# Layer-norm variance arithmetic moved from the Vector engine to GpSimd, with new semaphores around it

A Trainium2 kernel in raw Bass, reviewed for correctness before it was run.

## The reference

~~~python
import numpy as np
import jax
import jax.numpy as jnp
def _softmax(x, axis=-1):
    return jax.nn.softmax(x, axis=axis)
def _gelu(x):
    return jax.nn.gelu(x, approximate=True)
def _silu(x):
    return jax.nn.silu(x)
def _sigmoid(x):
    return jax.nn.sigmoid(x)
def _layernorm(x, axis=-1, eps=1e-05):
    m = jnp.mean(x, axis=axis, keepdims=True)
    v = jnp.var(x, axis=axis, keepdims=True)
    return (x - m) / jnp.sqrt(v + eps)
def _scatter_add(tgt, idx, src, axis=0):
    return tgt.at[idx].add(src)
def _segment_sum(src, seg, n):
    return jax.ops.segment_sum(src, seg, n)
kernel_name = 'mk_adj_ffn_d1_adj_r2_c25afa'
def setup_inputs(seed: int=0):
    np.random.seed(seed)
    _w = jnp.asarray
    def _rec_inputs():
        import jax
        import jax.numpy as jnp
        _gk = jax.random.key(seed)
        x = 7.22e-05 + 1 * jax.random.normal(jax.random.fold_in(_gk, 1), (16, 512, 128), jnp.float32)
        _a = jax.random.bernoulli(jax.random.fold_in(_gk, 2), 0.00390625, (512, 512))
        _a = jnp.logical_or(_a, jnp.swapaxes(_a, -1, -2))
        _a = jnp.logical_or(_a, jnp.eye(512, dtype=bool))
        _af = _a.astype(jnp.float32)
        _af = _af * jax.random.uniform(jax.random.fold_in(_gk, 3), (512, 512), jnp.float32, 0.05, 0.000976562)
        adj = _af
        return (x, adj)
    x, adj = _rec_inputs()
    def _L0_gnn_setup():
        import jax, jax.numpy as jnp
        import numpy as np
        N_STEPS = 8
        SPATIAL_SCALE = 1.0
        key = jax.random.key(seed)
        ks = jax.random.split(key, 6)
        B, N, D = (32, 512, 128)
        x = jax.random.normal(ks[0], (B, N, D), dtype=jnp.float32)
        adj_mx = jax.random.uniform(ks[1], (N, N), dtype=jnp.float32) / N
        alpha_train = jnp.ones((N,), dtype=jnp.float32)
        w = jnp.eye(D, dtype=jnp.float32) + 0.01 * jax.random.normal(ks[2], (D, D), dtype=jnp.float32)
        d = jax.random.uniform(ks[3], (D,), dtype=jnp.float32)
        fc_in_w = jax.random.normal(ks[4], (D, D), dtype=jnp.float32) * (1.0 / np.sqrt(D))
        fc_in_b = jnp.zeros((D,), dtype=jnp.float32)
        return {'x': x, 'adj_mx': adj_mx, 'alpha_train': alpha_train, 'w': w, 'd': d, 'fc_in_w': fc_in_w, 'fc_in_b': fc_in_b, 'vt': 0}
    _L0_gnn_all = _L0_gnn_setup()
    _L0_gnn_in = {k: v for k, v in _L0_gnn_all.items() if k in ('alpha_train', 'w', 'd', 'fc_in_w', 'fc_in_b')}
    del _L0_gnn_all
    def _L0_ffn_setup():
        import jax, jax.numpy as jnp
        import numpy as np
        NUM_EXPERTS = 8
        TOP_K = 2
        B, S, D = (8, 4096, 128)
        def _moe(tokens, router_w, w1, b1, w2, b2):
            N = tokens.shape[0]
            E = router_w.shape[0]
            logits = tokens.astype(jnp.float32) @ router_w.astype(jnp.float32).T
            probs = jax.nn.softmax(logits, axis=-1)
            rw, re = jax.lax.top_k(probs, TOP_K)
            if TOP_K > 1:
                rw = rw / jnp.maximum(rw.sum(-1, keepdims=True), 1e-12)
            rw = rw.astype(tokens.dtype)
            combine = jnp.zeros((N, E), tokens.dtype).at[jnp.arange(N)[:, None], re].set(rw)
            out = tokens
            for e in range(E):
                h = jax.nn.gelu(tokens @ w1[e] + b1[e], approximate=False)
                y = h @ w2[e] + b2[e]
                out = out + combine[:, e:e + 1] * y
            return out
        key = jax.random.key(seed)
        ks = jax.random.split(key, 4)
        scale = 1.0 / np.sqrt(D).astype(np.float32)
        return {'input_embeddings': jax.random.normal(ks[0], (B, S, D), jnp.float32), 'router_w': jax.random.normal(ks[1], (NUM_EXPERTS, D), jnp.float32) * scale, 'w1': jax.random.normal(ks[2], (NUM_EXPERTS, D, D), jnp.float32) * scale, 'b1': jnp.zeros((NUM_EXPERTS, D), jnp.float32), 'w2': jax.random.normal(ks[3], (NUM_EXPERTS, D, D), jnp.float32) * scale, 'b2': jnp.zeros((NUM_EXPERTS, D), jnp.float32)}
    _L0_ffn_all = _L0_ffn_setup()
    _L0_ffn_in = {k: v for k, v in _L0_ffn_all.items() if k in ('router_w', 'w1', 'b1', 'w2', 'b2')}
    del _L0_ffn_all
    return {'x': x, 'adj': adj, 'L0_gnn_alpha_train': _L0_gnn_in['alpha_train'], 'L0_gnn_w': _L0_gnn_in['w'], 'L0_gnn_d': _L0_gnn_in['d'], 'L0_gnn_fc_in_w': _L0_gnn_in['fc_in_w'], 'L0_gnn_fc_in_b': _L0_gnn_in['fc_in_b'], 'L0_ffn_router_w': _L0_ffn_in['router_w'], 'L0_ffn_w1': _L0_ffn_in['w1'], 'L0_ffn_b1': _L0_ffn_in['b1'], 'L0_ffn_w2': _L0_ffn_in['w2'], 'L0_ffn_b2': _L0_ffn_in['b2']}
def reference(x, adj, L0_gnn_alpha_train, L0_gnn_w, L0_gnn_d, L0_gnn_fc_in_w, L0_gnn_fc_in_b, L0_ffn_router_w, L0_ffn_w1, L0_ffn_b1, L0_ffn_w2, L0_ffn_b2):
    import jax
    import jax.numpy as jnp
    def _L0_gnn_ref(x, adj_mx, alpha_train, w, d, fc_in_w, fc_in_b, vt):
        import jax, jax.numpy as jnp
        import numpy as np
        N_STEPS = 8
        SPATIAL_SCALE = 1.0
        x0 = jax.lax.stop_gradient(x)
        h = jnp.einsum('bnd,ed->bne', x, fc_in_w) + fc_in_b
        alph = jax.nn.sigmoid(alpha_train)[:, None]
        d_clamped = jnp.clip(d, 0.0, 1.0)
        w_eff = w * d_clamped @ w.T
        dt = jnp.float32(SPATIAL_SCALE / N_STEPS)
        def euler_step(h, _):
            ax = jnp.einsum('nm,bmd->bnd', adj_mx, h)
            f = alph * 0.5 * (ax - h) + h @ w_eff - h + x0
            return (h + dt * f, None)
        h, _ = jax.lax.scan(euler_step, h, None, length=N_STEPS)
        return h
    def _L0_ffn_ref(input_embeddings, router_w, w1, b1, w2, b2):
        import jax, jax.numpy as jnp
        import numpy as np
        NUM_EXPERTS = 8
        TOP_K = 2
        B, S, D = (8, 4096, 128)
        def _moe(tokens, router_w, w1, b1, w2, b2):
            N = tokens.shape[0]
            E = router_w.shape[0]
            logits = tokens.astype(jnp.float32) @ router_w.astype(jnp.float32).T
            probs = jax.nn.softmax(logits, axis=-1)
            rw, re = jax.lax.top_k(probs, TOP_K)
            if TOP_K > 1:
                rw = rw / jnp.maximum(rw.sum(-1, keepdims=True), 1e-12)
            rw = rw.astype(tokens.dtype)
            combine = jnp.zeros((N, E), tokens.dtype).at[jnp.arange(N)[:, None], re].set(rw)
            out = tokens
            for e in range(E):
                h = jax.nn.gelu(tokens @ w1[e] + b1[e], approximate=False)
                y = h @ w2[e] + b2[e]
                out = out + combine[:, e:e + 1] * y
            return out
        b, s, d = input_embeddings.shape
        tokens = input_embeddings.reshape(b * s, d)
        return _moe(tokens, router_w, w1, b1, w2, b2).reshape(b, s, d)
    x = x + _L0_gnn_ref(_layernorm(x, axis=-1), adj, L0_gnn_alpha_train, L0_gnn_w, L0_gnn_d, L0_gnn_fc_in_w, L0_gnn_fc_in_b, 0)
    x = x + _L0_ffn_ref(_layernorm(x, axis=-1), L0_ffn_router_w, L0_ffn_w1, L0_ffn_b1, L0_ffn_w2, L0_ffn_b2)
    return x
_drawn_inputs = setup_inputs
def setup_inputs(seed=0):
    import zlib
    import numpy as np
    out = dict(_drawn_inputs(seed))
    spreads = {'L0_gnn_alpha_train': (1.0, 0.6),
     'L0_gnn_fc_in_b': (0.0, 0.1),
     'L0_ffn_b1': (0.0, 0.446),
     'L0_ffn_b2': (0.0, 0.307)}
    factors = {'adj': 3.03}
    for name, (base, spread) in spreads.items():
        noise = np.random.default_rng([zlib.crc32(name.encode()), seed]).standard_normal(out[name].shape)
        drawn = base * np.exp(spread * noise) if base else spread * noise
        out[name] = jnp.asarray(drawn.astype(out[name].dtype))
    for name, factor in factors.items():
        out[name] = (out[name] * factor).astype(out[name].dtype)
    return out
~~~

## The kernel before

This version passed the check below.

Parts that the change does not touch are left out, as marked.

~~~python
import concourse.bass as bass
from concourse import mybir
from contextlib import ExitStack
from math import comb as binomial
FP32 = mybir.dt.float32
F32R = mybir.dt.float32r
I32 = mybir.dt.int32
ALU = mybir.AluOpType
ACT = mybir.ActivationFunctionType
AX = mybir.AxisListType
P = 128
STEPS = 8
DT = 1.0 / STEPS
EPS = 1e-5
BABY = 3
LAG = 5
RING = 6
def build(nc, x, adj, alpha, w, d, fc_w, fc_b, router_w, w1, b1, w2, b2, comb_rows, x0_rows, out):
    B, N, D = x.shape
    E = router_w.shape[0]
    NT = N // P
    GB = 2
    GROUPS = B // GB
    T = NT * GB
    ITEMS = GB * E
    W = GB * D
    C = 2 * E
    R = 32
    H = N // 2
    K = STEPS + 1
    assert D == P and K == BABY * BABY and N == 512
    ctx = ExitStack()
    with ctx:
        def sb(name, shape, dt=FP32):
            return ctx.enter_context(nc.sbuf_tensor(name, shape, dt))
        def sem(name):
            return ctx.enter_context(nc.semaphore(name))
# ... lines 38 to 43 left out
        LT = sb("LT", [P, BABY, 2, NT, N], F32R)
        M = sb("M", [P, 2, BABY, BABY, D], F32R)
# ... lines 46 to 61 left out
        GT = sb("GT", [P, GB, BABY, 2, N], F32R)
        y1s = GT[:, 1].rearrange("p i s n -> p (i s n)")[:, 0:2 * T * D] \
            .rearrange("p (s t b c) -> p s t b c", s=2, t=NT, b=GB)
        Q = sb("Q", [P, BABY, NT, GB, D])
# ... lines 66 to 69 left out
        SK = scr[:, 0]
        crep = scr[:, 1]
        z = scr[:, 0, 0:T, :].rearrange("p (t b) c -> p t b c", b=GB)
        res = scr[:, 1, 0:T, :].rearrange("p (t b) c -> p t b c", b=GB)
        bn = sb("bn", [P, 2, T, 6])
        mv = sb("mv", [P, 2, 3, T])
        ve = sb("ve", [P, 2, T])
        rstd = sb("rstd", [P, 2, T])
        shift = sb("shift", [P, T])
# ... lines 79 to 110 left out
        bank = [ctx.enter_context(nc.psum_tensor(f"bank{i}", [P, 512], FP32)) for i in range(8)]
# ... lines 112 to 118 left out
        set_own = sem("set_own")
        lnat_summed = sem("lnat_summed")
        lnat_ready, lnat_hi, lnat_lo = sem("lnat_ready"), sem("lnat_hi"), sem("lnat_lo")
        wt_ready, weff_mm = sem("wt_ready"), sem("weff_mm")
        pow_mm, pow_ready = sem("pow_mm"), sem("pow_ready")
        lt_mm, lt_hi, lt_lo = sem("lt_mm"), sem("lt_hi"), sem("lt_lo")
        fr_mm, crep_mm, crep_ready = sem("fr_mm"), sem("crep_mm"), sem("crep_ready")
        m_sum, m_hi, m_lo = sem("m_sum"), sem("m_hi"), sem("m_lo")
        ones_ready, v2_mm, v2_read = sem("ones_ready"), sem("v2_mm"), sem("v2_read")
        wsp_hi = sem("wsp_hi")
        small_ready, b2_zero = sem("small_ready"), sem("b2_zero")
        x_in = [sem(f"x_in{b}") for b in range(GB)]
        xg_copied = sem("xg_copied")
        ln_own = [sem("ln1_own"), sem("ln2_own")]
        ln_ve = [sem("ln1_ve"), sem("ln2_ve")]
        ln_rstd = [sem("ln1_rstd"), sem("ln2_rstd")]
        x0_ready = sem("x0_ready")
        x0_hi, x0_lo = sem("x0_hi"), sem("x0_lo")
        x0t_mm, x0t_hi, x0t_lo = sem("x0t_mm"), sem("x0t_hi"), sem("x0t_lo")
        x0_kept, x0q_in, x0_turned = sem("x0_kept"), sem("x0q_in"), sem("x0_turned")
        gt_mm, gt_hi, gt_lo = sem("gt_mm"), sem("gt_hi"), sem("gt_lo")
        q_mm, q_ready = sem("q_mm"), sem("q_ready")
        y2_hi, y2_lo = sem("y2_hi"), sem("y2_lo")
        y1_mm, y1_add = sem("y1_mm"), sem("y1_add")
        y1_hi, y1_lo = sem("y1_hi"), sem("y1_lo")
        xq_ready = sem("xq_ready")
        h8_mm, x1_add = sem("h8_mm"), sem("x1_add")
        z_ready, res_ready = sem("z_ready"), sem("res_ready")
        zt_mm, zt_hi, zt_lo = sem("zt_mm"), sem("zt_hi"), sem("zt_lo")
        zt_moved = sem("zt_moved")
        lg_mm, rt_own, rt_pre, rt_tanh, comb_ready = (sem(n) for n in ("lg_mm", "rt_own", "rt_pre", "rt_tanh", "comb_ready"))
        rep_mm = sem("rep_mm")
        ct_high = sem("ct_high")
        comb_stored = sem("comb_stored")
        rep_in = [sem(f"rep_in{k}") for k in range(5)]
        up_mm, gelu_done, sc_ready = sem("up_mm"), sem("gelu_done"), sem("sc_ready")
        sc_hi, down_mm = sem("sc_hi"), sem("down_mm")
        sc_lo = sem("sc_lo")
        yt_copied, ot_mm = sem("yt_copied"), sem("ot_mm")
        out_add = sem("out_add")
        out_stored = sem("out_stored")
        LN_OWN = T + 2
        RT_OWN = 17
        MASKED = -3.0e38
        GT_BANK = [2, 3, 0, 1]
        Y1_BANK = [2, 3, 0, 1]
        H8_BANK = [4, 5, 6, 7]
        REP_ITEMS = [0, 2, 6, 8, 14]
        REP_BANK, REP_PE = [3, 7], 6
        Z_SCALE, Z_ITEM = 4, 10
        UP_BANK, SUM_BANK = [4, 5, 6], [0, 1]
        X0_BANK, X0_SETUP = [0, 5], [6, 7]
        CREP_BANK, FR_BANK, V2_BANK = [1, 2, 3], [2, 0, 7], 2
        ZT_FIRST = [7, 6]
        ZT_BANK, OT_BANK, LG_BANK = [7, 3], [2, 6], 7
        x_v = x.rearrange("(g b) (t p) c -> g b p t c", b=GB, p=P)
        out_v = out.rearrange("(g b) (t p) c -> g b p t c", b=GB, p=P)
# ... lines 176 to 187 left out
        def _(sp):
# ... lines 189 to 231 left out
            def expert_weights(h, g=None, more=False):
# ... lines 233 to 238 left out
                if more:
                    keep_x0(g + 1)
                if g is not None:
                    sp.wait_ge(q_ready, T * g + T)
                else:
                    sp.wait_ge(sc_ready, ITEMS * h)
                sp.wait_ge(comb_stored, 64 * h + 64)
                if g is not None:
                    replicate(h, 0, 2, 0, 0)
                    if more:
# ... lines 249 to 251 left out
                replicate(h, 2, 2, 0, 6)
                if g is not None:
                    sp.wait_ge(h8_mm, NT * g + NT)
                replicate(h, 3, 6, 1, 0)
# ... lines 256 to 267 left out
                store(g - 1)
            expert_weights(GROUPS - 1)
            store(GROUPS - 1)
            sp.wait_ge(out_stored, 1 + 32 * GROUPS)
        @block.gpsimd
        def _(pool):
            nc.gpsimd.memset(ident[:, :], 0.0).then_inc(pool_own, 1)
            pool.wait_ge(pool_own, 1)
            nc.gpsimd.affine_select(out=ident[:, :], in_=ident[:, :], compare_op=ALU.not_equal, fill=1.0,
                                    base=0, pattern=[[-1, P]], channel_multiplier=1).then_inc(pool_const, 1)
            nc.gpsimd.iota(rank_i[:, :, :], pattern=[[0, T], [-1, E]], base=E, channel_multiplier=0)
            nc.gpsimd.memset(b2_raw, 0.0).then_inc(b2_zero, 1)
            nc.gpsimd.memset(nhalf[:, :], -0.5).then_inc(pool_own, 1)
            pool.wait_ge(pool_own, 2)
            nc.gpsimd.tensor_copy(rank[:, :, :], rank_i[:, :, :]).then_inc(pool_const, 1)
            def inverse_root(n, g):
                pool.wait_ge(ln_ve[n], g + 1)
                nc.gpsimd.tensor_tensor(rstd[:, n, :], ve[:, n, :], nhalf[:, :], ALU.pow).then_inc(ln_rstd[n], 1)
                if n == 0:
                    pool.wait_ge(ln_rstd[0], 2 * g + 1)
                    nc.gpsimd.tensor_tensor(shift[:, :], mv[:, 0, 0, :], rstd[:, 0, :], ALU.mult).then_inc(ln_rstd[0], 1)
            def residual(h):
                pool.wait_ge(z_ready, GB * h + GB)
                pool.wait_ge(out_add, 1 + GB * h)
                nc.gpsimd.tensor_tensor(res, x1, z, ALU.add).then_inc(res_ready, 1)
            inverse_root(0, 0)
            def iteration(g, first=False, final=False):
                if not first:
                    residual(g - 1)
                if not final:
                    inverse_root(0, g + 1)
                inverse_root(1, g)
            iteration(0, first=True)
            with pool.Fori(1, GROUPS - 1) as g:
                iteration(g)
            iteration(GROUPS - 1, final=True)
            residual(GROUPS - 1)
        @block.scalar
        def _(act):
# ... lines 307 to 310 left out
            def scale_x0(g):
                act.wait_ge(ln_rstd[0], 2 * g + 2)
                for t in range(T):
                    last = nc.scalar.activation(x0[:, t // GB, t % GB, :], xn[:, t // GB, t % GB, :], ACT.Identity,
# ... lines 315 to 320 left out
            def copy_x(g):
                act.wait_ge(x0_ready, g + 1)
                if not (isinstance(g, int) and g == 0):
                    act.wait_ge(xq_ready, g)
                high(xg[:, :, :, :], xn[:, :, :, :]).then_inc(xg_copied, 1)
# ... lines 326 to 391 left out
            def experts(h, g=None, more=False):
                for i in range(ITEMS):
# ... lines 394 to 397 left out
                    nc.scalar.activation(hid[:, i % 2, :], bank[UP_BANK[i % 3]][:, :], ACT.Gelu,
                                         bias=cols[:, B1_COL + e:B1_COL + e + 1]).then_inc(gelu_done, 1)
                    if i == 1 and g is None:
                        copy_comb(h)
                    if i >= 1:
                        item_high(h, i - 1)
                    if i == Z_ITEM + 1 and g is not None:
                        high_z(g, 0)
                    if i == ITEMS - 4:
                        copy_sum(h, 0)
                    if i == Z_ITEM + 2 and g is not None:
                        high_z(g, 1)
                item_high(h, ITEMS - 1)
                if more:
                    high_turned(g + 1)
                copy_sum(h, 1)
                if g is not None and not more:
                    route_tanh(g)
            def iteration(g, first=False, final=False):
                if not first:
                    move_zt(g - 1)
                    high_gt(g, 3, 3)
                for p in range(2):
                    act.wait_ge(q_ready, T * g + NT * (p + 1))
                    high(y2s[:, 0, 2 * p:2 * p + 2], Q[:, 2, 2 * p:2 * p + 2]).then_inc(y2_hi, 1)
                    if p == 0 and not first:
                        copy_comb(g - 1)
                    if p == 0 and not final:
                        scale_x0(g + 1)
                        high_x0(g + 1)
                for t in range(NT):
                    act.wait_ge(y1_add, NT * g + t + 1)
                    high(y1s[:, 0, t], y1[:, t]).then_inc(y1_hi, 1)
                if not final:
                    copy_x(g + 1)
                if first:
# ... lines 434 to 440 left out
                else:
                    experts(g - 1, g, not final)
                    if not final:
                        high_gt(g + 1, 0, 0)
                        route_tanh(g)
                        for k in range(1, 3):
                            high_gt(g + 1, k, k)
            iteration(0, first=True)
            with act.Fori(1, GROUPS - 1) as g:
                iteration(g)
            iteration(GROUPS - 1, final=True)
            move_zt(GROUPS - 1)
            experts(GROUPS - 1)
        @block.vector
        def _(dve):
            v = nc.vector
            def low(dst, src, hi):
                return v.tensor_tensor(dst, src, hi.bitcast(FP32), ALU.subtract)
            def ln_stats(n, g, src, t):
                v.bn_stats(bn[:, n, t, :], src[:, t // GB, t % GB, :]).then_inc(ln_own[n], 1)
            def ln_var(n, g):
                mean_e, mean_o = bn[:, n, :, 1], bn[:, n, :, 4]
                if n == 0 and not (isinstance(g, int) and g == 0):
                    dve.wait_ge(ln_rstd[0], 2 * g)
                dve.wait_ge(ln_own[n], LN_OWN * g + T)
                v.tensor_tensor(mv[:, n, 1, :], mean_e, mean_o, ALU.subtract)
                v.tensor_tensor(mv[:, n, 2, :], bn[:, n, :, 2], bn[:, n, :, 5], ALU.add)
                v.tensor_tensor(mv[:, n, 0, :], mean_e, mean_o, ALU.add).then_inc(ln_own[n], 1)
                dve.wait_ge(ln_own[n], LN_OWN * g + T + 1)
                v.tensor_tensor(mv[:, n, 1, :], mv[:, n, 1, :], mv[:, n, 1, :], ALU.mult)
                v.tensor_scalar(mv[:, n, 0, :], mv[:, n, 0, :], -0.5, None, ALU.mult)
                v.tensor_scalar(mv[:, n, 2, :], mv[:, n, 2, :], 1.0 / D, EPS, ALU.mult, ALU.add).then_inc(ln_own[n], 1)
                dve.wait_ge(ln_own[n], LN_OWN * g + T + 2)
                v.scalar_tensor_tensor(out=ve[:, n, :], in0=mv[:, n, 1, :], scalar=0.25, in1=mv[:, n, 2, :],
                                       op0=ALU.mult, op1=ALU.add).then_inc(ln_ve[n], 1)
            def norm_x_stats(g, b):
                dve.wait_ge(x_in[b], 16 * g + 16)
                for t in range(NT):
                    ln_stats(0, g, xn, t * GB + b)
            def normalise(n, dst, src, t):
                return v.tensor_scalar(dst[:, t // GB, t % GB, :], src[:, t // GB, t % GB, :],
                                       mv[:, n, 0, t:t + 1], rstd[:, n, t:t + 1], ALU.add, ALU.mult)
            def scale_first_x0():
                dve.wait_ge(ln_rstd[0], 1)
                for t in range(T):
                    last = normalise(0, x0, xn, t)
                last.then_inc(x0_ready, 1)
            def scale_z(g, b, half):
                if b == 0 and half == 0:
                    dve.wait_ge(ln_rstd[1], g + 1)
                for t in (2 * half, 2 * half + 1):
                    last = normalise(1, z, x1, GB * t + b)
                if half == 1:
# ... lines 494 to 527 left out
            dve.wait_ge(sig_exp, 1)
            step(v.tensor_scalar(node[:, 1, :], node[:, 0, :], 1.0, None, ALU.add))
            step(v.reciprocal(node[:, 2, :], node[:, 1, :]))
            v.tensor_scalar(node[:, 3, :], node[:, 2, :], DT * 0.5, None, ALU.mult).then_inc(node_ready, 1)
            step(v.tensor_scalar(node[:, 0, :], node[:, 2, :], -DT * 0.5, 1.0 - DT, ALU.mult, ALU.add))
            dve.wait_ge(pool_const, 1)
            def diagonal(t):
                dve.wait_ge(adj_scaled, t + 1)
                diag = Lnat[:, t, t * P:(t + 1) * P]
                v.scalar_tensor_tensor(out=diag, in0=ident[:, :], scalar=node[:, 0, t:t + 1],
                                       in1=diag, op0=ALU.mult, op1=ALU.add).then_inc(lnat_ready, 1)
            def low_natural(t):
                dve.wait_ge(lnat_hi, t + 1)
                low(Lns[:, 1, t], Lnat[:, t, :], Lns[:, 0, t]).then_inc(lnat_lo, 1)
            for t in range(NT):
                diagonal(t)
                if t >= 1:
                    low_natural(t - 1)
            low_natural(NT - 1)
            low_lt(0)
            dve.wait_ge(rows_t, 2)
            dve.wait_ge(w_t, 1)
            v.tensor_copy(cols[:, NT:], bank[1][:, 2 * P:2 * P + E + 2 + E]).then_inc(cols_ready, 1)
            dve.wait_ge(cols_ready, 2)
            step(v.tensor_scalar(dclip[:, :], cols[:, D_COL:D_COL + 1], 0.0, 1.0, ALU.max, ALU.min))
            v.tensor_copy(wT[:, 0, :], bank[1][:, 0:P])
            v.tensor_scalar(wT[:, 1, :], bank[1][:, 0:P], dclip[:, :], None, ALU.mult).then_inc(wt_ready, 1)
            for b in range(GB):
                norm_x_stats(0, b)
            ln_var(0, 0)
            dve.wait_ge(weff_mm, 1)
            v.tensor_scalar(Rp[:, 0, :], bank[1][:, P:2 * P], DT, None, ALU.mult).then_inc(pow_ready, 1)
            low_lt(1, [0])
            v.tensor_scalar(ident_dt, ident[:, :], DT, None, ALU.mult)
            v.tensor_scalar(ones[:, :], ident[:, :], 0.0, 1.0, ALU.mult, ALU.add).then_inc(ones_ready, 1)
            scale_first_x0()
            power_out(1, 2, 1, bank[3])
            low_lt(1, [1])
            for t in range(2):
                v.tensor_reduce(node[:, 4, t:t + 1], Lnat[:, t, :], AX.X, ALU.add)
            power_out(2, 3, 2, bank[3])
            for b in range(GB):
                low_x0(0, b)
            low_lt(1, [2])
            for t in range(2, NT):
                last = v.tensor_reduce(node[:, 4, t:t + 1], Lnat[:, t, :], AX.X, ALU.add)
            last.then_inc(lnat_summed, 1)
            power_out(3, 5, 4, bank[1])
            def sum_powers(i):
                for k in range(STEPS - i):
                    last = v.scalar_tensor_tensor(out=SK[:, k, :], in0=Rp[:, i - 1, :], scalar=DT * binomial(k + i, i),
                                                  in1=ident_dt if i == 1 else SK[:, k, :],
                                                  op0=ALU.mult, op1=ALU.add)
                step(last)
            def evacuate_crep(c):
                dve.wait_ge(crep_mm, c + 1)
                for r in range(BABY):
                    k = STEPS - (BABY * c + r)
                    last = v.tensor_scalar(crep[:, k, :], bank[CREP_BANK[c]][:, r * D:(r + 1) * D],
                                           float(binomial(STEPS, k)), None, ALU.mult)
                last.then_inc(crep_ready, 1)
            dve.wait_ge(pow_ready, 4)
# ... lines 590 to 600 left out
            both = ident[:, 0:2 * R].rearrange("p (k r) -> p k r", r=R)
            v.tensor_tensor(pick[:, :, :], both[:, :, 0:E], both[:, :, E:2 * E], ALU.add)
            v.tensor_reduce(quarters[:, :, :], ident[:, :].rearrange("p (b h r) -> p b h r", b=GB, r=R), AX.X, ALU.add)
            first = P - R
            v.tensor_scalar(rts[:, 0:first], ident[:, 0:first], 0.0, None, ALU.mult)
            v.tensor_scalar(rts[:, first + C:], ident[:, C:], 0.0, None, ALU.mult)
            step(v.tensor_copy(rts[:, first:first + E], cols[:, RT_COL:RT_COL + E]))
            low(rts[:, first + E:first + C], cols[:, RT_COL:RT_COL + E], rts[:, first:first + E])
            for c in range(BABY):
                dve.wait_ge(fr_mm, c + 1)
                for r in range(BABY):
                    k = STEPS - (BABY * c + r)
                    src = bank[FR_BANK[c]][:, r * D:(r + 1) * D]
                    if k == STEPS:
                        last = v.tensor_copy(SK[:, k, :], src)
                    else:
                        last = v.scalar_tensor_tensor(out=SK[:, k, :], in0=src, scalar=float(binomial(STEPS, k)),
                                                      in1=ident_dt if k == STEPS - 1 else SK[:, k, :],
                                                      op0=ALU.mult, op1=ALU.add)
                last.then_inc(m_sum, 1)
                if c == 0:
                    low_lt(2, [0])
                else:
                    low_gt(0, 2 * c - 1, 1 + c)
            for b in range(GB):
                norm_x_stats(1, b)
            ln_var(0, 1)
            dve.wait_ge(m_hi, 1)
            low(M[:, 1], SK.rearrange("p (j i) c -> p j i c", i=BABY), M[:, 0]).then_inc(m_lo, 1)
            low_lt(2, [1])
            def bias_term(i):
                cj = crep.rearrange("p (j i) c -> p j i c", i=BABY)
                for t in range(NT):
                    last = v.scalar_tensor_tensor(out=bias[:, t], in0=cj[:, :, i, :], scalar=node[:, 3 + i, t:t + 1],
                                                  in1=cj[:, :, 0, :] if i == 1 else bias[:, t],
                                                  op0=ALU.mult, op1=ALU.add)
                step(last)
            dve.wait_ge(crep_ready, BABY)
            dve.wait_ge(lnat_summed, 1)
            bias_term(1)
            dve.wait_ge(v2_mm, 1)
            v.tensor_tensor(v2_diag, bank[V2_BANK][:, :].rearrange("p (t c) -> p t c", c=P),
                            ident[:, :].unsqueeze(1).to_broadcast([P, NT, P]), ALU.mult).then_inc(v2_read, 1)
            dve.wait_ge(v2_read, 1)
            step(v.tensor_reduce(node[:, 5, :], v2_diag, AX.X, ALU.add))
            low_lt(2, [2])
            bias_term(2)
# ... lines 648 to 651 left out
            def split_b2():
                dve.wait_ge(b2_in, 16 * 3 * (P // R))
                step(v.tensor_copy(b2_high.bitcast(F32R), b2_raw[:, 1]))
                step(v.tensor_tensor(b2_high, b2_raw[:, 1], b2_high, ALU.subtract))
                step(v.tensor_copy(b2_top.bitcast(F32R), b2_raw[:, 0]))
                step(v.tensor_tensor(b2_top, b2_top, b2_high, ALU.add))
                for b in range(GB):
                    for half in range(2):
                        last = v.tensor_scalar(b2s[:, b, half, :], b2_top, quarters[:, b, half:half + 1], None, ALU.mult)
                last.then_inc(small_ready, 1)
            def per_token(k):
# ... lines 663 to 668 left out
            def route_start(h):
                dve.wait_ge(lg_mm, h + 1)
                routed(h, 1, v.transpose(lgT[:, :, :].rearrange("p t r -> p (t r)"), bank[LG_BANK][:, 0:H]))
                lg = lgT[:, :, 0:C].rearrange("p t (s e) -> p t e s", s=2)
                routed(h, 2, v.tensor_reduce(rt[:, 2], lg, AX.X, ALU.add))
                routed(h, 3, v.tensor_reduce(rm[:, 0, :], rt[:, 2], AX.X, ALU.max))
                routed(h, 4, v.tensor_tensor(rt[:, 0], rt[:, 2], per_token(0), ALU.subtract))
            def route_on(h, part):
                if part == 0:
                    routed(h, 5, v.scalar_tensor_tensor(out=rt[:, 5], in0=rt[:, 0], scalar=0.0, in1=rank[:, :, :],
                                                        op0=ALU.is_equal, op1=ALU.mult))
                    routed(h, 6, v.tensor_reduce(rm[:, 1, :], rt[:, 5], AX.X, ALU.max))
                    routed(h, 7, v.tensor_tensor(rt[:, 3], rt[:, 5], per_token(1), ALU.is_equal))
                    routed(h, 8, v.scalar_tensor_tensor(out=rt[:, 1], in0=rt[:, 3], scalar=MASKED, in1=rt[:, 0],
                                                        op0=ALU.mult, op1=ALU.add))
                    v.tensor_reduce(rm[:, 3, :], rt[:, 1], AX.X, ALU.max).then_inc(rt_pre, 1)
                elif part == 1:
                    dve.wait_ge(rt_pre, h + 1)
                    routed(h, 9, v.tensor_tensor(rt[:, 2], rt[:, 1], per_token(3), ALU.subtract))
                    routed(h, 10, v.scalar_tensor_tensor(out=rt[:, 5], in0=rt[:, 2], scalar=0.0, in1=rank[:, :, :],
                                                        op0=ALU.is_equal, op1=ALU.mult))
                    routed(h, 11, v.tensor_reduce(rm[:, 2, :], rt[:, 5], AX.X, ALU.max))
                    v.tensor_tensor(rt[:, 4], rt[:, 5], per_token(2), ALU.is_equal).then_inc(rt_own, 1)
                elif part == 2:
                    dve.wait_ge(rt_tanh, h + 1)
                    v.tensor_scalar(rm[:, 5, :], rm[:, 4, :], -0.5, 0.5, ALU.mult, ALU.add)
                    routed(h, 13, v.tensor_scalar(rm[:, 6, :], rm[:, 4, :], 0.5, 0.5, ALU.mult, ALU.add))
                    v.tensor_tensor(rt[:, 0], rt[:, 3], per_token(5), ALU.mult)
                    routed(h, 14, v.tensor_tensor(rt[:, 5], rt[:, 4], per_token(6), ALU.mult))
                else:
                    routed(h, 15, v.tensor_tensor(cc[:, :, 3, :], rt[:, 0], rt[:, 5], ALU.add))
                    routed(h, 16, v.tensor_copy(cc[:, :, 0:4:2, :].bitcast(F32R), twice(cc[:, :, 3, :])))
                    routed(h, 17, v.tensor_tensor(cc[:, :, 1, :], cc[:, :, 3, :], cc[:, :, 0, :], ALU.subtract))
                    if not (isinstance(h, int) and h == 0):
                        dve.wait_ge(comb_stored, 64 * h)
                        dve.wait_ge(ct_high, h)
# ... lines 705 to 708 left out
            def add_out(h, b):
# ... lines 710 to 712 left out
                v.tensor_tensor(outs[:, b, :, :], bank[OT_BANK[b]][:, :].rearrange("p (t c) -> p t c", c=D),
                                res[:, :, b, :], ALU.add).then_inc(out_add, 1)
            def scale_item(h, i, by_pe):
                dve.wait_ge(gelu_done, ITEMS * h + i + 1)
                if by_pe:
                    dve.wait_ge(rep_mm, i + 1)
                elif i in REP_ITEMS:
                    dve.wait_ge(rep_in[REP_ITEMS.index(i)], 16 * h + 16)
                if i >= 3:
                    wait_low(dve, h, i - 3)
                v.tensor_tensor(scaled[:, i % 3, :], hid[:, i % 2, :], bank[REP_BANK[i % 2]][:, :] if by_pe else rep(i),
                                ALU.mult).then_inc(sc_ready, 1)
            def item_low(h, i):
                dve.wait_ge(sc_hi, ITEMS * h + i + 1)
                low(scs[:, i % RING, 1, :], scaled[:, i % 3, :], scs[:, i % RING, 0, :]).then_inc(sc_lo, 1)
            def experts(h, g=None, more=False):
                for i in range(ITEMS):
                    scale_item(h, i, g is None and i < REP_PE)
                    if i >= 1:
                        item_low(h, i - 1)
                    if i == 1 and g is not None:
                        ln_var(1, g)
                    if Z_SCALE <= i < Z_SCALE + 4 and g is not None:
                        scale_z(g, (i - Z_SCALE) // 2, (i - Z_SCALE) % 2)
                    if i in (Z_ITEM + 1, Z_ITEM + 2) and g is not None:
                        low_z(g, i - Z_ITEM - 1)
                item_low(h, ITEMS - 1)
                add_out(h, 0)
                if g is not None:
                    route_start(g)
                if more:
                    for b in range(GB):
                        low_turned(g + 1, b)
                    route_on(g, 0)
                    low_gt(g + 1, 0, 0)
                elif g is not None:
                    for part in range(4):
                        route_on(g, part)
# ... lines 751 to 755 left out
            def iteration(g, first=False, final=False):
                if not first and not final:
                    for b in range(GB):
                        norm_x_stats(g + 1, b)
                if not first:
                    low_gt(g, 3, 3)
                def low_y2(p):
                    dve.wait_ge(y2_hi, 2 * g + p + 1)
                    low(y2s[:, 1, 2 * p:2 * p + 2], Q[:, 2, 2 * p:2 * p + 2],
                        y2s[:, 0, 2 * p:2 * p + 2]).then_inc(y2_lo, 1)
                if not first:
                    dve.wait_ge(res_ready, g)
                for i in range(T):
                    b, t = q_tile(i)
                    dve.wait_ge(q_mm, T * g + i + 1)
                    src = bank[GT_BANK[i % 4]][:, 0:BABY * D].rearrange("p (j c) -> p j c", c=D)
                    v.tensor_tensor(Q[:, :, t, b, :], src, bias[:, t], ALU.add).then_inc(q_ready, 1)
                    if not first and i < 2:
                        route_on(g - 1, 2 + i)
                    if first and i in (1, 3):
                        low_weights(i // 2)
                    if not first and not final and i == 2:
                        ln_var(0, g + 1)
                    if i == T - 3:
                        low_y2(0)
                    if not final and i == T - 2:
                        low_x0(g + 1, 0)
                low_y2(1)
                if not final:
                    low_x0(g + 1, 1)
                def low_y1(t):
                    dve.wait_ge(y1_hi, NT * g + t + 1)
                    low(y1s[:, 1, t], y1[:, t], y1s[:, 0, t]).then_inc(y1_lo, 1)
                for t in range(NT):
                    dve.wait_ge(y1_mm, NT * g + t + 1)
                    if t == 0:
                        dve.wait_ge(y2_lo, 2 * g + 2)
                    v.tensor_tensor(y1[:, t], bank[Y1_BANK[t]][:, 0:W].rearrange("p (b c) -> p b c", c=D),
                                    Q[:, 1, t], ALU.add).then_inc(y1_add, 1)
                    if t >= 1:
                        low_y1(t - 1)
                low_y1(NT - 1)
                dve.wait_ge(xg_copied, g + 1)
                dve.wait_ge(q_ready, T * g + T)
                v.tensor_tensor(Q[:, 0], Q[:, 0], xg[:, :, :, :], ALU.add).then_inc(xq_ready, 1)
                if not first and not final:
                    for b in range(GB):
                        turn_x0(g + 1, b)
                def x1_stats(t):
                    dve.wait_ge(x1_add, NT * g + t + 1)
                    for b in range(GB):
                        ln_stats(1, g, x1, GB * t + b)
                dve.wait_ge(xq_ready, g + 1)
                for t in range(NT):
                    dve.wait_ge(h8_mm, NT * g + t + 1)
                    v.tensor_tensor(x1[:, t], bank[H8_BANK[t]][:, 0:W].rearrange("p (b c) -> p b c", c=D),
                                    Q[:, 0, t], ALU.add).then_inc(x1_add, 1)
                    if t >= 1:
                        x1_stats(t - 1)
                x1_stats(NT - 1)
                if first:
                    ln_var(1, g)
                    for b in range(GB):
                        low_x0t(g + 1, b)
                    split_b2()
                    for b in range(GB):
                        for half in range(2):
                            scale_z(g, b, half)
                    for k in range(2):
                        low_gt(g + 1, k, k)
                    for b in range(GB):
                        low_z(g, b, ZT_FIRST)
                    low_gt(g + 1, 2, 2)
                    route_start(g)
                    route_on(g, 0)
                    route_on(g, 1)
                else:
                    experts(g - 1, g, not final)
            iteration(0, first=True)
            with dve.Fori(1, GROUPS - 1) as g:
                iteration(g)
            iteration(GROUPS - 1, final=True)
            experts(GROUPS - 1)
        @block.tensor
        def _(pe):
# ... lines 841 to 864 left out
            def power_tile(k, a):
                for t in range(NT):
                    if k == 1 and a == 0:
                        pe.wait_ge(lt_lo, t + 1)
                    c = slice(a * P, (a + 1) * P)
# ... lines 870 to 925 left out
            for m in range(NT):
                for k in range(2):
                    last = pe.matmul(bank[V2_BANK][:, :], ones[:, :], LT[:, 1, k, m, :],
                                     start=(m == 0 and k == 0), stop=(m == NT - 1 and k == 1))
            last.then_inc(v2_mm, 1)
            power_tile(2, 2)
# ... lines 932 to 971 left out
            def experts(h, g=None, more=False):
                for s in range(ITEMS + LAG):
                    if s < ITEMS:
                        b, e = s // E, s % E
                        if s >= 3:
                            pe.wait_ge(gelu_done, ITEMS * h + s - 2)
                        elif g is not None:
                            pe.wait_ge(x1_add, NT * g + s + 1)
                        elif UP_BANK[s] in OT_BANK:
# ... lines 981 to 983 left out
                        mm3(bank[UP_BANK[s % 3]][:, :], w1s[:, 0, e, :], w1s[:, 1, e, :],
                            zT[:, 0, b, :], zT[:, 1, b, :], True, True).then_inc(up_mm, 1)
                        if s == 1 and g is None:
                            pe.wait_ge(ct_high, h + 1)
                            replicate(h, 0)
                        if 1 <= s < REP_PE and g is None:
                            replicate(h, s)
                    i = s - LAG
                    if i >= 0:
# ... lines 993 to 996 left out
                        if e == 0:
                            for half in range(2):
                                pe.matmul(bank[SUM_BANK[b]][:, half * H:(half + 1) * H], b2s[:, b, half, :], combT[:, :],
                                          start=False, stop=False)
                    if s in (Z_ITEM, Z_ITEM + 1) and g is not None:
                        transpose_z(g, s - Z_ITEM)
                    if s == ITEMS - 1:
# ... lines 1004 to 1011 left out
                if more:
                    nodes_product(1)
                    nodes_product(2)
            def iteration(g, first=False, final=False):
                if not first:
                    nodes_product(3)
# ... lines 1018 to 1064 left out
_INS = ['x', 'adj', 'L0_gnn_alpha_train', 'L0_gnn_w', 'L0_gnn_d', 'L0_gnn_fc_in_w', 'L0_gnn_fc_in_b',
        'L0_ffn_router_w', 'L0_ffn_w1', 'L0_ffn_b1', 'L0_ffn_w2', 'L0_ffn_b2']
def kernel(**inputs):
# ... lines 1068 to 1073 left out
    for name in _INS:
        a = _np.ascontiguousarray(inputs[name])
        arrays[f"in_{name}_dram"] = a
        args.append(nc.dram_tensor(f"in_{name}_dram", a.shape, _mybir.dt.from_np(a.dtype), kind="ExternalInput").ap())
    shape = arrays["in_x_dram"].shape
    E, (B, N) = inputs["L0_ffn_router_w"].shape[0], shape[0:2]
    args.append(nc.dram_tensor("comb_rows", (B // 2, 2, E, N), _mybir.dt.float32, kind="Internal").ap())
    args.append(nc.dram_tensor("x0_rows", (2, N, shape[2]), _mybir.dt.float32, kind="Internal").ap())
    args.append(nc.dram_tensor("out_0_dram", shape, _mybir.dt.float32, kind="ExternalOutput").ap())
# ... lines 1083 to 1086 left out
~~~

## The change

The change takes the small [P, T] combination of even and odd `bn_stats` results off the busy Vector queue and runs it on GpSimd, just ahead of the inverse square root that already runs there. The Vector engine now only emits `bn_stats`, so `ln_own` counts T per group. A new pair `ln_sums` steps the GpSimd arithmetic. Two waits on `ln_rstd` keep the Vector engine from overwriting `bn` before GpSimd has consumed it. The fused 0.25 multiply-add becomes a `tensor_scalar` followed by a `tensor_tensor`.

~~~diff
--- before.py
+++ after.py
@@ -130,8 +130,9 @@
         x_in = [sem(f"x_in{b}") for b in range(GB)]
         xg_copied = sem("xg_copied")
         ln_own = [sem("ln1_own"), sem("ln2_own")]
         ln_ve = [sem("ln1_ve"), sem("ln2_ve")]
+        ln_sums = [sem("ln1_sums"), sem("ln2_sums")]
         ln_rstd = [sem("ln1_rstd"), sem("ln2_rstd")]
         x0_ready = sem("x0_ready")
         x0_hi, x0_lo = sem("x0_hi"), sem("x0_lo")
         x0t_mm, x0t_hi, x0t_lo = sem("x0t_mm"), sem("x0t_hi"), sem("x0t_lo")
@@ -156,9 +157,8 @@
         sc_lo = sem("sc_lo")
         yt_copied, ot_mm = sem("yt_copied"), sem("ot_mm")
         out_add = sem("out_add")
         out_stored = sem("out_stored")
-        LN_OWN = T + 2
         RT_OWN = 17
         MASKED = -3.0e38
         GT_BANK = [2, 3, 0, 1]
         Y1_BANK = [2, 3, 0, 1]
@@ -279,9 +279,23 @@
             nc.gpsimd.memset(b2_raw, 0.0).then_inc(b2_zero, 1)
             nc.gpsimd.memset(nhalf[:, :], -0.5).then_inc(pool_own, 1)
             pool.wait_ge(pool_own, 2)
             nc.gpsimd.tensor_copy(rank[:, :, :], rank_i[:, :, :]).then_inc(pool_const, 1)
+            def variance(n, g):
+                mean_e, mean_o = bn[:, n, :, 1], bn[:, n, :, 4]
+                pool.wait_ge(ln_own[n], T * g + T)
+                nc.gpsimd.tensor_tensor(mv[:, n, 1, :], mean_e, mean_o, ALU.subtract)
+                nc.gpsimd.tensor_tensor(mv[:, n, 2, :], bn[:, n, :, 2], bn[:, n, :, 5], ALU.add)
+                nc.gpsimd.tensor_tensor(mv[:, n, 0, :], mean_e, mean_o, ALU.add).then_inc(ln_sums[n], 1)
+                pool.wait_ge(ln_sums[n], 2 * g + 1)
+                nc.gpsimd.tensor_tensor(mv[:, n, 1, :], mv[:, n, 1, :], mv[:, n, 1, :], ALU.mult)
+                nc.gpsimd.tensor_scalar(mv[:, n, 0, :], mv[:, n, 0, :], -0.5, None, ALU.mult)
+                nc.gpsimd.tensor_scalar(mv[:, n, 2, :], mv[:, n, 2, :], 1.0 / D, EPS, ALU.mult, ALU.add)
+                nc.gpsimd.tensor_scalar(mv[:, n, 1, :], mv[:, n, 1, :], 0.25, None, ALU.mult).then_inc(ln_sums[n], 1)
+                pool.wait_ge(ln_sums[n], 2 * g + 2)
+                nc.gpsimd.tensor_tensor(ve[:, n, :], mv[:, n, 1, :], mv[:, n, 2, :], ALU.add).then_inc(ln_ve[n], 1)
             def inverse_root(n, g):
+                variance(n, g)
                 pool.wait_ge(ln_ve[n], g + 1)
                 nc.gpsimd.tensor_tensor(rstd[:, n, :], ve[:, n, :], nhalf[:, :], ALU.pow).then_inc(ln_rstd[n], 1)
                 if n == 0:
                     pool.wait_ge(ln_rstd[0], 2 * g + 1)
@@ -457,25 +471,12 @@
             def low(dst, src, hi):
                 return v.tensor_tensor(dst, src, hi.bitcast(FP32), ALU.subtract)
             def ln_stats(n, g, src, t):
                 v.bn_stats(bn[:, n, t, :], src[:, t // GB, t % GB, :]).then_inc(ln_own[n], 1)
-            def ln_var(n, g):
-                mean_e, mean_o = bn[:, n, :, 1], bn[:, n, :, 4]
-                if n == 0 and not (isinstance(g, int) and g == 0):
-                    dve.wait_ge(ln_rstd[0], 2 * g)
-                dve.wait_ge(ln_own[n], LN_OWN * g + T)
-                v.tensor_tensor(mv[:, n, 1, :], mean_e, mean_o, ALU.subtract)
-                v.tensor_tensor(mv[:, n, 2, :], bn[:, n, :, 2], bn[:, n, :, 5], ALU.add)
-                v.tensor_tensor(mv[:, n, 0, :], mean_e, mean_o, ALU.add).then_inc(ln_own[n], 1)
-                dve.wait_ge(ln_own[n], LN_OWN * g + T + 1)
-                v.tensor_tensor(mv[:, n, 1, :], mv[:, n, 1, :], mv[:, n, 1, :], ALU.mult)
-                v.tensor_scalar(mv[:, n, 0, :], mv[:, n, 0, :], -0.5, None, ALU.mult)
-                v.tensor_scalar(mv[:, n, 2, :], mv[:, n, 2, :], 1.0 / D, EPS, ALU.mult, ALU.add).then_inc(ln_own[n], 1)
-                dve.wait_ge(ln_own[n], LN_OWN * g + T + 2)
-                v.scalar_tensor_tensor(out=ve[:, n, :], in0=mv[:, n, 1, :], scalar=0.25, in1=mv[:, n, 2, :],
-                                       op0=ALU.mult, op1=ALU.add).then_inc(ln_ve[n], 1)
             def norm_x_stats(g, b):
                 dve.wait_ge(x_in[b], 16 * g + 16)
+                if not (isinstance(g, int) and g == 0):
+                    dve.wait_ge(ln_rstd[0], 2 * g)
                 for t in range(NT):
                     ln_stats(0, g, xn, t * GB + b)
             def normalise(n, dst, src, t):
                 return v.tensor_scalar(dst[:, t // GB, t % GB, :], src[:, t // GB, t % GB, :],
@@ -553,9 +554,8 @@
             v.tensor_copy(wT[:, 0, :], bank[1][:, 0:P])
             v.tensor_scalar(wT[:, 1, :], bank[1][:, 0:P], dclip[:, :], None, ALU.mult).then_inc(wt_ready, 1)
             for b in range(GB):
                 norm_x_stats(0, b)
-            ln_var(0, 0)
             dve.wait_ge(weff_mm, 1)
             v.tensor_scalar(Rp[:, 0, :], bank[1][:, P:2 * P], DT, None, ALU.mult).then_inc(pow_ready, 1)
             low_lt(1, [0])
             v.tensor_scalar(ident_dt, ident[:, :], DT, None, ALU.mult)
@@ -623,9 +623,8 @@
                 else:
                     low_gt(0, 2 * c - 1, 1 + c)
             for b in range(GB):
                 norm_x_stats(1, b)
-            ln_var(0, 1)
             dve.wait_ge(m_hi, 1)
             low(M[:, 1], SK.rearrange("p (j i) c -> p j i c", i=BABY), M[:, 0]).then_inc(m_lo, 1)
             low_lt(2, [1])
             def bias_term(i):
@@ -729,10 +728,8 @@
                 for i in range(ITEMS):
                     scale_item(h, i, g is None and i < REP_PE)
                     if i >= 1:
                         item_low(h, i - 1)
-                    if i == 1 and g is not None:
-                        ln_var(1, g)
                     if Z_SCALE <= i < Z_SCALE + 4 and g is not None:
                         scale_z(g, (i - Z_SCALE) // 2, (i - Z_SCALE) % 2)
                     if i in (Z_ITEM + 1, Z_ITEM + 2) and g is not None:
                         low_z(g, i - Z_ITEM - 1)
@@ -773,10 +770,8 @@
                     if not first and i < 2:
                         route_on(g - 1, 2 + i)
                     if first and i in (1, 3):
                         low_weights(i // 2)
-                    if not first and not final and i == 2:
-                        ln_var(0, g + 1)
                     if i == T - 3:
                         low_y2(0)
                     if not final and i == T - 2:
                         low_x0(g + 1, 0)
@@ -805,17 +800,18 @@
                     dve.wait_ge(x1_add, NT * g + t + 1)
                     for b in range(GB):
                         ln_stats(1, g, x1, GB * t + b)
                 dve.wait_ge(xq_ready, g + 1)
+                if not first:
+                    dve.wait_ge(ln_rstd[1], g)
                 for t in range(NT):
                     dve.wait_ge(h8_mm, NT * g + t + 1)
                     v.tensor_tensor(x1[:, t], bank[H8_BANK[t]][:, 0:W].rearrange("p (b c) -> p b c", c=D),
                                     Q[:, 0, t], ALU.add).then_inc(x1_add, 1)
                     if t >= 1:
                         x1_stats(t - 1)
                 x1_stats(NT - 1)
                 if first:
-                    ln_var(1, g)
                     for b in range(GB):
                         low_x0t(g + 1, b)
                     split_b2()
                     for b in range(GB):
~~~

## The check

The check is the build for the chip, then a run in the instruction-level simulator with its race detector on. The run must end, and the outputs must be finite and agree with the reference within bounds. The ways it can end:

A. it passes
B. a data race: two accesses to the same memory (SBUF, PSUM or DRAM) that nothing orders, a PSUM bank conflict among them
C. a semaphore race: a wait that different increments can meet, or an increment or clear that is not ordered with a wait and can change what the wait sees
D. deadlock or hang: instructions wait on each other for ever, whether the build finds the cycle, the simulator stops, or the run times out
E. NaN or inf turns up in an output or on the way
F. wrong values: finite, but they differ from the reference by more than the check allows
G. a read of memory that was never written or still holds another tile's data, or an access out of bounds
H. the build refuses the kernel: no space, an operand or instruction that the hardware rules do not allow, or a check of the builder such as low-precision accumulation
I. the chip stops the program with an error

## The review, before the run

**Counts.** T = NT·GB = 8.
- `ln_own[n]` now receives 8 increments per group from `ln_stats`, and `pool.wait_ge(ln_own[n], T * g + T)` asks for 8, 16, and so on. No shown line still uses the removed `LN_OWN`.
- `ln_sums[n]` gets two increments per group, against waits of 2g+1 and 2g+2.
- `ln_ve[n]` still gets one per group, and `ln_rstd[0]` two.
- Each semaphore has one incrementing engine. The next round's increments come only after the earlier wait has passed, so no wait can be met by the wrong increment.

**`bn` reuse.**
- For n = 0, `norm_x_stats(g)` waits `ln_rstd[0] >= 2 * g`. GpSimd has then finished variance, root and shift of group g-1.
- For n = 1, `dve.wait_ge(ln_rstd[1], g)` precedes the x1 statistics. Both are safe.

**`mv`, `rstd`, `shift`, `ve` across groups.**
- GpSimd rewrites `mv[:, 0]` for g+1 only after the statistics for g+1. Those follow the Vector wait on the shift of g, so the read of `mv[:, 0, 0, :]` by the shift is ordered.
- `scale_first_x0` and `scale_z` read `mv` on the Vector engine before that engine issues the next `bn_stats`, whose increments gate GpSimd.
- ScalarE's reads of `rstd` and `shift` should stay ordered through the reload of `xn` and `x_in`, as before. Some of those lines are left out.

**Deadlock.**
- In trip g the Vector engine waits for `ln_rstd[0] >= 2(g+1)`. GpSimd posts that in its trip g-1, from statistics the Vector engine made in its own trip g-1, or in setup for group 1.
- `residual(g-2)` stands before it on GpSimd. The Vector engine already waited for that one through `res_ready` in trip g-1.
- The peeled first and final trips match: `norm_x_stats(1)` is in setup, and no g+1 statistics are made in the final trip. No cycle found.

**Inside `variance`.** The first three instructions write `mv` planes 1, 2 and 0. The third increments `ln_sums`, and the wait for 2g+1 covers all three, just as `iota` before `nhalf` is covered in the existing setup. The next group is:
- `tensor_tensor(mv[:, n, 1, :], mv[:, n, 1, :], mv[:, n, 1, :], ALU.mult)`
- the scaling of plane 0
- the scaling of plane 2
- `tensor_scalar(mv[:, n, 1, :], mv[:, n, 1, :], 0.25, None, ALU.mult).then_inc(ln_sums[n], 1)`

The fourth instruction reads and rewrites the plane the first one writes, and no wait stands between them. The first instruction increments nothing. The wait for 2g+2 comes after the fourth, so it protects only the final add. The old Vector code had no such pair, because its 0.25 sat in the `scalar_tensor_tensor` after the wait.

Other same-engine dependences shown on GpSimd and the Vector engine are waited for, among them:
- memset to `affine_select` on `ident`, through `pool_own`
- `iota` to `tensor_copy`
- `rstd` to `shift`, through `ln_rstd`
- the Vector `step` and `routed` chains

That consistency suggests the detector does not accept program order as completion. The Trainium skill's "GPSIMD Engine Reference" says completion gates only what waits on an instruction's semaphore and does not hold back the next Pool instruction. It also says each core handles its own 16 partitions, one instruction after another. Since these operands share partitions, silicon would probably give the right value. A detector without that exemption reports a read-after-write and a write-after-write on `mv[:, 0, 1, :]`, already at `inverse_root(0, 0)`.

**Shapes, rules, numerics.**
- All operands are fp32 SBUF [P, 8] views over the same 128 partitions. GpSimd touches no PSUM here.
- The formula 0.25·(me−mo)² + (M2e+M2o)/D + EPS is unchanged, and so is the mean's sign.
- Two more semaphores should fit within the 256 on the core, of which some are reserved.

**Least trust.** The fourth instruction of the second group, the 0.25 scaling of `mv` plane 1.

Chances: A 20%, B 72%, C 2%, D 2%, E 0.5%, F 1%, G 0.5%, H 2%, I 0%.

Forecast: B

## The result

The version failed with a data race.

~~~text
RaceCondition: Single-core race (core 0)
READ(mv) without proper synchronization with prior op WRITE(mv) which is Pool instruction #15, but this READ is only synchronized with Pool instructions through #14.
Prior Instruction I-278 :  PL TensorTensor wait:S[ln1_sums]>=1 out=[dt.float32@mv_set+8:[[48, 128], [1, 8]]] in=[dt.float32@mv_set+8:[[48, 128], [1, 8]], dt.float32@mv_set+8:[[48, 128], [1, 8]]] op=AluOpType.mult 
Current Instruction I-281 :  PL TensorScalarPtr out=[dt.float32@mv_set+8:[[48, 128], [1, 8]]] in=[dt.float32@mv_set+8:[[48, 128], [1, 8]], 0.25] op0=AluOpType.mult reverse0=False op1=AluOpType.bypass reverse1=False apply_transpose=False is_tensor_scalar_addr=False is_scalar_tensor_tensor=False is_tensor_tensor_scan=False negate_second_output=False  update:S[ln1_sums]++1
~~~

## The repair

A later version passed the same check. Against the failing version:

~~~diff
--- before.py
+++ after.py
@@ -280,24 +280,25 @@
             nc.gpsimd.memset(nhalf[:, :], -0.5).then_inc(pool_own, 1)
             pool.wait_ge(pool_own, 2)
             nc.gpsimd.tensor_copy(rank[:, :, :], rank_i[:, :, :]).then_inc(pool_const, 1)
             def variance(n, g):
                 mean_e, mean_o = bn[:, n, :, 1], bn[:, n, :, 4]
                 pool.wait_ge(ln_own[n], T * g + T)
                 nc.gpsimd.tensor_tensor(mv[:, n, 1, :], mean_e, mean_o, ALU.subtract)
                 nc.gpsimd.tensor_tensor(mv[:, n, 2, :], bn[:, n, :, 2], bn[:, n, :, 5], ALU.add)
                 nc.gpsimd.tensor_tensor(mv[:, n, 0, :], mean_e, mean_o, ALU.add).then_inc(ln_sums[n], 1)
-                pool.wait_ge(ln_sums[n], 2 * g + 1)
-                nc.gpsimd.tensor_tensor(mv[:, n, 1, :], mv[:, n, 1, :], mv[:, n, 1, :], ALU.mult)
+                pool.wait_ge(ln_sums[n], 3 * g + 1)
                 nc.gpsimd.tensor_scalar(mv[:, n, 0, :], mv[:, n, 0, :], -0.5, None, ALU.mult)
                 nc.gpsimd.tensor_scalar(mv[:, n, 2, :], mv[:, n, 2, :], 1.0 / D, EPS, ALU.mult, ALU.add)
-                nc.gpsimd.tensor_scalar(mv[:, n, 1, :], mv[:, n, 1, :], 0.25, None, ALU.mult).then_inc(ln_sums[n], 1)
-                pool.wait_ge(ln_sums[n], 2 * g + 2)
+                nc.gpsimd.tensor_scalar(ve[:, n, :], mv[:, n, 1, :], 0.25, None, ALU.mult).then_inc(ln_sums[n], 1)
+                pool.wait_ge(ln_sums[n], 3 * g + 2)
+                nc.gpsimd.tensor_tensor(mv[:, n, 1, :], mv[:, n, 1, :], ve[:, n, :], ALU.mult).then_inc(ln_sums[n], 1)
+                pool.wait_ge(ln_sums[n], 3 * g + 3)
                 nc.gpsimd.tensor_tensor(ve[:, n, :], mv[:, n, 1, :], mv[:, n, 2, :], ALU.add).then_inc(ln_ve[n], 1)
             def inverse_root(n, g):
                 variance(n, g)
                 pool.wait_ge(ln_ve[n], g + 1)
                 nc.gpsimd.tensor_tensor(rstd[:, n, :], ve[:, n, :], nhalf[:, :], ALU.pow).then_inc(ln_rstd[n], 1)
                 if n == 0:
                     pool.wait_ge(ln_rstd[0], 2 * g + 1)
                     nc.gpsimd.tensor_tensor(shift[:, :], mv[:, 0, 0, :], rstd[:, 0, :], ALU.mult).then_inc(ln_rstd[0], 1)
             def residual(h):
~~~

## Why

The fault is in the second group of instructions in `variance`, the code that moved to GpSimd:

`nc.gpsimd.tensor_tensor(mv[:, n, 1, :], mv[:, n, 1, :], mv[:, n, 1, :], ALU.mult)`

then the scalings of planes 0 and 2, then

`nc.gpsimd.tensor_scalar(mv[:, n, 1, :], mv[:, n, 1, :], 0.25, None, ALU.mult).then_inc(ln_sums[n], 1)`

The last line reads the square that the first line writes. The first line increments no semaphore, and no wait stands between them. The next wait, `pool.wait_ge(ln_sums[n], 2 * g + 2)`, comes after the reader, so it protects only the instructions behind it, the final add first.

The tool's message fits this pair. `mv` is `[P, 2, 3, T]` with T = 8, so a row holds 48 elements, and `mv_set+8` is n = 0, plane 1. I-278 is a `mult` that waits for `S[ln1_sums]>=1`. With n = 0 that wait is 2g+1 at g = 0, which is the call `inverse_root(0, 0)` ahead of the loop. I-281 is the 0.25 scaling, which carries `update:S[ln1_sums]++1`.

The message says this read is "only synchronized with Pool instructions through #14" while the write is #15. The last wait before the pair is met by the increment on the last of the three sums, which precedes the square. The two scalings between the pair did not satisfy the detector. It reported the read; the write-after-write on the same plane is there too, but is not in the message.

The Vector code that was removed had no such pair. It squared plane 1, incremented on the last instruction of that group, waited, and applied 0.25 inside the fused `scalar_tensor_tensor` after that wait. Splitting the fused instruction put a new dependence before the wait.

In the repair the 0.25 scaling reads plane 1 as the subtraction left it, which the wait for `3 * g + 1` covers, and writes `ve[:, n, :]`. It increments `ln_sums`. The new line

`pool.wait_ge(ln_sums[n], 3 * g + 2)`

orders that write, and the scaling's read of plane 1, before the product `mv[:, n, 1, :]` times `ve[:, n, :]`. The product increments too, and `3 * g + 3` orders it before the final add, which reads the product and overwrites `ve`. The formula is the same in value: d · (0.25 · d) in place of 0.25 · (d · d).

This is a cure. Every dependence in the chain now crosses a completion semaphore, and three increments per group match the waits 3g+1, 3g+2 and 3g+3. Using `ve` early is also ordered against the previous group's `pow`. For n = 0 the `shift` wait on `ln_rstd[0]` covers it. For n = 1 `dve.wait_ge(ln_rstd[1], g)` holds back the statistics that let the next `variance` start.

Moving the product behind the two plane scalings puts independent work before the wait, but the wait is what removes the race. Routing through `ve` was probably not necessary either. Keeping the old order, with an increment on the square, a wait before the 0.25 scaling and the wait counts redone to match, should also do (not run). The scalings of planes 0 and 2, the `bn` guards on the Vector engine and the `ln_own` counts are not part of the fault, and the repair leaves them alone.

## On a chip

Probably only the checker objects, though nothing shown settles it. The Trainium skill's "GPSIMD Engine Reference" reports stale reads where a Pool instruction reads partitions that a different core wrote in the preceding Pool instruction, whereas here both instructions use the same partitions, so each core reads what it wrote itself. The page does not say whether a core's own earlier write has always landed before its next instruction reads it, and no chip run is shown.

## The review in hindsight

The review was right in letter and place. The deciding step was to list the second group in order, ask of each instruction which plane it reads and which earlier instruction wrote it, and notice that the square increments nothing and that the wait for 2g+2 comes after its reader. Comparing with the other GpSimd and Vector dependences that the review listed, all of them waited for, supported the view that the detector does not take program order as completion. It also placed the first occurrence correctly at `inverse_root(0, 0)`.

The run shows no flaw in it. It predicted a write-after-write beside the read-after-write; the message names only the read.

## What to carry to other kernels

When a fused instruction is split into two, or a chain is moved to another engine, redo the dependence list for the new chain: check for each read and each overwrite of what an earlier compute instruction touched (pairs of matmuls on TensorE apart, unless they run on different row tiles and write one PSUM bank) that a wait or an explicit drain stands before it, the wait met, directly or through another engine's wait, by an increment that the earlier access itself carries or, as in this kernel, that a later compute instruction of the same engine carries, or a drain (not a nop or a later DMA, unless its engine has waited for the access or drained first). A wait placed after the group does not protect a reader inside the group, and the two instructions in between did not satisfy the race detector here. On GpSimd, program order is not completion, so treat a same-engine dependence like one across engines. Check in-place updates of one plane first.
